# A change to a kernel

A Trainium2 kernel in Tile for eight cores. Each change is traced through the code before it is run; then its result is given, and at the end why.

## The inputs

From the reference program:

~~~python
kernel_name = 'mk_cond_seq_d2_seqx_r4_787b85'
~~~

The reference program's inputs, by name, type and shape, before any split over the cores:

~~~text
x: bfloat16 [2, 1024, 288]
cond_1152: bfloat16 [2, 288]
L0_cond_W_qkv: bfloat16 [288, 864]
L0_cond_b_qkv: bfloat16 [864]
L0_cond_W_proj: bfloat16 [288, 288]
L0_cond_b_proj: bfloat16 [288]
L0_cond_W_fc1: bfloat16 [288, 1152]
L0_cond_b_fc1: bfloat16 [1152]
L0_cond_W_fc2: bfloat16 [1152, 288]
L0_cond_b_fc2: bfloat16 [288]
L0_cond_W_ada: bfloat16 [288, 1728]
L0_cond_b_ada: bfloat16 [1728]
L1_cond_w_adaln: bfloat16 [288, 1728]
L1_cond_b_adaln: bfloat16 [1728]
L1_cond_w_qkv: bfloat16 [288, 864]
L1_cond_b_qkv: bfloat16 [864]
L1_cond_w_proj: bfloat16 [288, 288]
L1_cond_b_proj: bfloat16 [288]
L1_cond_w_gate: bfloat16 [288, 4]
L1_cond_w1: bfloat16 [4, 288, 1152]
L1_cond_b1: bfloat16 [4, 1152]
L1_cond_w2: bfloat16 [4, 1152, 288]
L1_cond_b2: bfloat16 [4, 288]
~~~

## The kernel

This version passes the check below.

~~~python
import concourse.bass as bass
import concourse.tile as tile
from concourse import mybir
from concourse.libnrt import PhysicalAddress, logical_to_physical_core_id
from concourse.masks import make_identity
F32 = mybir.dt.float32
F16 = mybir.dt.float16
BF16 = mybir.dt.bfloat16
ACTF = mybir.ActivationFunctionType
OP = mybir.AluOpType
AX = mybir.AxisListType
PSUM = bass.MemoryType.PSUM
SHIFT = 30.0
DEN_MIN, DEN_MAX = 1e-28, 1e30
QS = 18 ** -0.5
KV_V = 512
KV_W = 512 + 304
GELU = ACTF.Gelu_apprx_tanh
GELU_C = 0.7978845608028654
def input_shard_spec():
    return {"x": ("core_a", ("core_b", "hbm"), None), "cond_1152": ("core_a", None)}
def chip_peers(arm):
    node = arm.node_id_4
    base = arm.logical % 128 - arm.logical % 8
    addr = [PhysicalAddress.from_phys(logical_to_physical_core_id(base + r, node, trn_type="TRN2"))
            for r in range(8)]
    return arm.logical % 8, addr
def kk(k):
    return 97 if k == 2 else 96
def kernel(tc, ins, outs):
    nc = tc.nc
    with tc.tile_pool(name="w", bufs=1) as W, tc.tile_pool(name="act", bufs=1) as A, \
            tc.tile_pool(name="tmp", bufs=3) as T, \
            tc.tile_pool(name="ps_s", bufs=2, space=PSUM) as PS, \
            tc.tile_pool(name="ps_o", bufs=1, space=PSUM) as PO, \
            tc.tile_pool(name="ps_m", bufs=2, space=PSUM) as PM:
        with tc.manual_schedule(engines={mybir.EngineType.PE, mybir.EngineType.Activation, mybir.EngineType.DVE,
                                        mybir.EngineType.Pool}):
            Kernel(tc, nc, ins, outs[0], W, A, T, PS, PO, PM).run()
class Kernel:
    def __init__(self, tc, nc, ins, out, W, A, T, PS, PO, PM):
        self.tc, self.nc, self.ins, self.out = tc, nc, ins, out
        self.W, self.A, self.T, self.PS, self.PO, self.PM = W, A, T, PS, PO, PM
        self.gate_dep = None
        self.last_gelu = None
    def mps(self, dt=F32, n=512):
        return self.PM.tile([128, n], dt, name="ps_m", tag="m")
    def order(self, later, earlier, sync=False):
        self.tc.add_manual_dep(
            later.ins, earlier.ins.name,
            mybir.DependencyInfo(mybir.DependencyClass.Sync if sync else mybir.DependencyClass.NoSync,
                                 mybir.DependencyReason.DATA), reason="order")
    def dma(self, eng, out, in_):
        d = eng.dma_start(out=out, in_=in_)
        if self.gate_dep is not None:
            self.order(d, self.gate_dep, sync=True)
        return d
    def load_aug(self, eng, name, w, b, n, tag=None):
        t = self.W.tile([97, 3, n], BF16, name=name, tag=tag or name)
        self.dma(eng, t[0:96, :, :], w.rearrange("(k p) n -> p k n", p=96))
        self.dma(eng, t[96:97, 2, :], b)
        return t
    def load_qkv(self, l, w, b, engs):
        wr = w.rearrange("(k p) n -> p k n", p=96)
        with self.nc.allow_non_contiguous_dma(reason="16 short runs per bias row"):
            for i in range(2):
                self.dma(engs[1], self.wqk[l][96:97, 2, i, :, :].rearrange("p q (h d) -> p (q h) d", d=32)[:, :, 0:18],
                         b[None, 288 * i:288 * (i + 1)].rearrange("o (h d) -> o h d", d=18))
        self.dma(engs[0], self.qkv_w[l][0:96, :, 0:576], wr[:, :, 0:576])
        self.dma(engs[0], self.qkv_w[l][0:96, :, 576:864], wr[:, :, 576:864])
        self.dma(engs[1], self.qkv_w[l][96:97, 2, 576:864], b[None, 576:864])
    def clear_qk(self, l, eng):
        w = self.wqk[l]
        eng.memset(w[96:97, 2], 0.0)
        for i, v in enumerate((-SHIFT / QS, 1.0)):
            eng.memset(w[96:97, 2, i, :, :].rearrange("p q (h d) -> p (q h) d", d=32)[:, :, 18:19], v)
        eng.memset(w[0:96], 0.0)
    def pad_qk(self, l, engs, parts=(0, 1)):
        w, src = self.wqk[l], self.qkv_w[l]
        for n, (i, q) in enumerate((i, q) for i in parts for q in range(4)):
            engs[n % len(engs)].tensor_copy(
                w[0:96, :, i, q, :].rearrange("p k (h d) -> p k h d", d=32)[:, :, :, 0:18],
                src[0:96, :, i * 288 + q * 72:i * 288 + (q + 1) * 72].rearrange("p k (h d) -> p k h d", d=18))
    def act_set_exp(self):
        p = self.nc.scalar.preload_act_table_set("exp_and_others")
        if self.last_gelu is not None:
            self.order(p, self.last_gelu)
    def ln_stats(self, src):
        nc, T = self.nc, self.T
        st = T.tile([128, 6], F32, name="st", tag="st")
        mv = T.tile([128, 2], F32, name="mv", tag="mv")
        rs = T.tile([128, 1], F32, name="rs", tag="rs")
        nc.vector.bn_stats(st[:], src)
        nc.vector.bn_aggr(mv[:], st[:])
        nc.vector.tensor_scalar(rs[:], mv[:, 1:2], 1e-6, None, OP.add)
        nc.gpsimd.tensor_tensor(rs[:], rs[:], self.mhalf[:], OP.pow)
        return mv, rs
    def ln_stats2(self, x):
        nc, T = self.nc, self.T
        st = T.tile([128, 2, 6], F32, name="st2", tag="st2", bufs=1)
        mv = T.tile([128, 2, 2], F32, name="mv2", tag="mv2", bufs=1)
        rs = T.tile([128, 2], F32, name="rs2", tag="rs2", bufs=1)
        for t in range(2):
            nc.vector.bn_stats(st[:, t, :], x[:, t, :])
        for t in range(2):
            nc.vector.bn_aggr(mv[:, t, :], st[:, t, :])
        nc.vector.tensor_scalar(rs[:], mv[:, :, 1], 1e-6, None, OP.add)
        nc.gpsimd.tensor_tensor(rs[:], rs[:], self.mhalf[:].to_broadcast([128, 2]), OP.pow)
        return [(mv[:, t, :], rs[:, t:t + 1]) for t in range(2)]
    def ln_apply(self, src, xh, mr):
        return self.nc.vector.tensor_scalar(xh, src, mr[0][:, 0:1], mr[1][:], OP.subtract, OP.mult)
    def transposes(self, xh):
        ps = self.PM.tile([96, 3, 128], F16, name="ps_t", tag="m")
        for c in range(3):
            self.nc.tensor.transpose(ps[:, c, :], xh[:, c * 96:(c + 1) * 96], self.ident[:])
        return ps
    def modulate(self, ps, hT, ss, o, act_help):
        nc = self.nc
        for c in range(3):
            if act_help:
                nc.scalar.activation(hT[0:96, c, :], ps[:, c, :], ACTF.Identity,
                                     bias=ss[:, o + c:o + c + 1], scale=ss[:, o + 3 + c:o + 4 + c])
            else:
                nc.vector.tensor_scalar(hT[0:96, c, :], ps[:, c, :],
                                        ss[:, o + 3 + c:o + 4 + c], ss[:, o + c:o + c + 1], OP.mult, OP.add)
    def warm(self, n, pool=None, tag=None):
        ps = pool.tile([128, 512], F32, name="warm", tag=tag) if pool else self.mps()
        for _ in range(n):
            self.nc.tensor.matmul(ps[:], lhsT=self.zero[:, 0:128], rhs=self.zero[:], start=True, stop=True)
    def new_hT(self, name):
        t = self.A.tile([97, 3, 128], F16, name=name)
        self.nc.gpsimd.memset(t[96:97, 2, :], 1.0)
        return t
    def ada_cols(self, l, o, first=False):
        nc = self.nc
        w = self.ada_w[l]
        ss = self.ss[l]
        ps = self.PS.tile([128, 1024], F32, name="s_ps", tag="s") if first else self.mps()
        for jj in range(2):
            j = jj + o // 2
            for c in range(3):
                for k in range(3):
                    nc.tensor.matmul(ps[:, jj * 3 + c:jj * 3 + c + 1],
                                     lhsT=w[0:kk(k), k, j * 288 + c * 96:j * 288 + c * 96 + 128],
                                     rhs=self.sc[0:kk(k), k:k + 1], start=(k == 0), stop=(k == 2))
        nc.vector.tensor_copy(ss[:, o:o + 3], ps[0:96, 0:3])
        nc.vector.tensor_scalar(ss[:, o + 3:o + 6], ps[0:96, 3:6], 1.0, None, OP.add)
    def ada_gate(self, l, j, dt=F32):
        nc = self.nc
        ps = self.PS.tile([128, 512], F32, name="s_ps", tag="s") if (l, j) == (1, 5) else self.mps()
        for k in range(3):
            nc.tensor.matmul(ps[:, 0:288], lhsT=self.scb[0:kk(k), k, :],
                             rhs=self.ada_w[l][0:kk(k), k, j * 288:(j + 1) * 288], start=(k == 0), stop=(k == 2))
        gt = self.W.tile([128, 288], dt, name="g%d_%d" % (l, j), tag="g%d%d" % (l, j))
        nc.vector.tensor_copy(gt[:], ps[:, 0:288])
        return gt
    def k_proj(self, l, t, hT, engs, pool=None, tag=None):
        nc = self.nc
        for p, e in enumerate(engs):
            n = 4 // len(engs)
            ps = pool.tile([128, 512], F32, name="k_ps", tag=tag) if pool else self.mps()
            for k in range(3):
                for i in range(n):
                    nc.tensor.matmul(ps[:, i * 128:(i + 1) * 128], lhsT=self.wqk[l][0:kk(k), k, 1, n * p + i, :],
                                     rhs=hT[0:kk(k), k, :], start=(k == 0 and i == 0), stop=(k == 2),
                                     skip_group_check=True)
            dst = self.kv[l][t][0][:, p * n * 128:(p + 1) * n * 128]
            if e is nc.scalar:
                nc.scalar.copy(dst, ps[:, 0:128 * n])
            else:
                nc.vector.tensor_copy(dst, ps[:, 0:128 * n])
    def v_proj(self, l, t, hT):
        nc = self.nc
        ps = self.mps()
        for k in range(3):
            nc.tensor.matmul(ps[:, 0:288], lhsT=hT[0:kk(k), k, :], rhs=self.qkv_w[l][0:kk(k), k, 576:864],
                             start=(k == 0), stop=(k == 2))
        nc.vector.tensor_copy(self.kv[l][t][0][:, KV_V:].rearrange("p (h d) -> p h d", d=19)[:, :, 0:18],
                              ps[:, 0:288].rearrange("p (h d) -> p h d", d=18))
    def q_proj(self, l, t, hT, act, wide=False, parts=(0, 1)):
        nc = self.nc
        for p in parts:
            ps = self.PS.tile([128, 1024], F32, name="q_ps", tag="s") if wide else self.mps()
            for k in range(3):
                for i in range(2):
                    nc.tensor.matmul(ps[:, i * 128:(i + 1) * 128], lhsT=self.wqk[l][0:kk(k), k, 0, 2 * p + i, :],
                                     rhs=hT[0:kk(k), k, :], start=(k == 0 and i == 0), stop=(k == 2),
                                     skip_group_check=True)
            for j in range(4):
                r = slice(32 * j, 32 * j + 32)
                dst, src = self.qm[t][r, j, 2 * p:2 * p + 2, :], ps[r, 0:256].rearrange("p (q n) -> p q n", n=128)
                if p in act:
                    nc.scalar.copy(dst, src)
                else:
                    nc.vector.tensor_copy(dst, src)
    def exchange(self, l, ts):
        tc = self.tc
        recv = [self.kv[l][t][j] for j in range(1, 4) for t in ts]
        with tc.collective(replica_groups=[list(range(8))], shared_outs=[t[:] for t in recv], sems=4) as cc:
            passed = cc.remote_sem_update_broadcast(cc.sems[3]).ins
            for arm in tc.SwitchCoreId([mybir.EngineType.Pool], n=512):
                r, addr = chip_peers(arm)
                for j in range(1, 4):
                    pa = addr[r - r % 4 + (r - j) % 4]
                    for t in ts:
                        cc.remote_dma(self.kv[l][t][j][:], self.kv[l][t][0][:], remote_sem=cc.sems[j - 1],
                                      pid=pa.pnc, routing_id=pa.rid, dma_engine_mask=0xffff)
            for j in range(1, 4):
                cc.wait_inc(cc.sems[j - 1], 16 * len(ts), acquire=[self.kv[l][t][j][:] for t in ts])
            cc.wait_inc(cc.sems[3], passed.remote_sem_inc(), acquire=[self.kv[l][ts[-1]][3][:]])
    def S(self, u):
        nc = self.nc
        l, qt, halves = self.units[u]
        sp = self.PS.tile([128, 2, 512], F32, name="s_ps", tag="s")
        for i, (q, (j, kt)) in enumerate(halves):
            nc.tensor.matmul(sp[:, i, :], lhsT=self.kv[l][kt][j][:, q * 128:(q + 1) * 128],
                             rhs=self.qm[qt][:, :, q, :], start=True, stop=True)
        pt = self.T.tile([128, 2, 512], BF16, name="pt", tag="pt", bufs=3)
        nc.scalar.activation(pt[:], sp[:], ACTF.Exp, scale=QS)
        self.pts[u] = pt
    def PV(self, u):
        nc = self.nc
        l, qt, halves = self.units[u]
        pt = self.pts.pop(u)
        n = self.seen.get((l, qt), 0)
        if n == 0:
            self.o_ps[l, qt] = self.PO.tile([128, 512], F32, name="o_ps%d" % qt, tag="o%d" % qt)
        o = self.o_ps[l, qt]
        last = None
        for i, (q, (j, kt)) in enumerate(halves):
            for jh in range(4):
                h = 4 * q + jh
                last = nc.tensor.matmul(
                    o[:, h * 19:(h + 1) * 19], lhsT=pt[:, i, jh * 128:(jh + 1) * 128],
                    rhs=self.kv[l][kt][j][:, KV_V + h * 19:KV_V + (h + 1) * 19],
                    start=(n == 0 and jh == 0 and i == 0), stop=(n == 15), skip_group_check=True)
        self.seen[l, qt] = n + 1
        return last
    def range_check(self, l, t):
        nc, T = self.nc, self.T
        den = self.o_ps[l, t][:, 0:304].rearrange("p (h d) -> p h d", d=19)[:, :, 18]
        low = T.tile([128, 16], F32, name="low", tag="low", bufs=2)
        good = T.tile([128, 16], F32, name="good", tag="good", bufs=2)
        cnt = T.tile([128, 1], F16, name="cntg", tag="cntg", bufs=2)
        nc.vector.tensor_scalar(low[:], den, DEN_MIN, None, OP.is_ge)
        nc.vector.scalar_tensor_tensor(good[:], den, DEN_MAX, low[:], OP.is_le, OP.mult)
        with nc.allow_low_precision(reason="a count of at most 16 is exact in fp16"):
            nc.vector.tensor_reduce(cnt[:], good[:], AX.X, OP.add)
        return cnt
    def range_flag(self, cnt):
        nc = self.nc
        ps = self.mps()
        nc.tensor.matmul(ps[:, 0:1], lhsT=self.ones[:], rhs=cnt[:], start=True, stop=True)
        flag = self.T.tile([1, 1], mybir.dt.int32, name="flag", tag="flag", bufs=2)
        nc.vector.tensor_scalar(flag[:], ps[0:1, 0:1], 2047.5, None, OP.is_lt)
        return flag
    def true_max_attention(self, l, t):
        tc, nc, T = self.tc, self.nc, self.T
        o = self.o_ps[l, t]
        sp = self.PS.tile([128, 8, 128], F32, name="s_ps", tag="s")
        pT = self.PM.tile([128, 1024], BF16, name="ps_t", tag="m")
        buf = T.tile([128, 36 * 128], BF16, name="hmall", tag="hmall", bufs=2)
        mx = T.tile([128, 2], F32, name="mx", tag="mx", bufs=1)
        pf, pf2 = buf[:, 0:1024], buf[:, 1024:2048]
        qmf = self.qm[t][:].rearrange("p j q n -> p (j q n)")
        pe, dve, act = self.sems[l, t]
        with tc.tile_critical(name="true_max_%d_%d" % (l, t), sync_engine=mybir.EngineType.PE, no_gpsimd_drain=True):
            E = mybir.EngineType
            engs = [E.PE, E.DVE, E.Activation]
            nc.tensor.matmul(o[:, 0:304], lhsT=self.zero[:, 0:128], rhs=self.zero[:, 0:304],
                             start=True, stop=True, skip_group_check=True)
            with nc.Fori(0, 4, engines=engs) as q, nc.Fori(0, 4, engines=engs) as jh:
                n = q * 4 + jh
                nc.tensor.wait_ge(act, n)
                for i in range(8):
                    mm = nc.tensor.matmul(sp[:, i, :], lhsT=qmf[:, bass.ds((jh * 4 + q) * 128, 128)],
                                          rhs=self.kv[l][i % 2][i // 2][:, bass.ds(q * 128, 128)],
                                          start=(i % 4 == 0), stop=True, skip_group_check=True)
                mm.then_inc(pe, 1)
                nc.vector.wait_ge(pe, n * 3 + 1)
                nc.vector.tensor_reduce(mx[:, 0:1], sp[:], AX.XY, OP.max).then_inc(dve, 1)
                nc.vector.wait_ge(dve, n * 3 + 1)
                nc.vector.tensor_scalar(mx[:, 1:2], mx[:, 0:1], -QS, None, OP.mult).then_inc(dve, 1)
                nc.scalar.wait_ge(dve, n * 3 + 2)
                nc.scalar.activation(pf, sp[:].rearrange("p i n -> p (i n)"), ACTF.Exp, bias=mx[:, 1:2],
                                     scale=QS).then_inc(act, 1)
                nc.tensor.wait_ge(act, n + 1)
                for i in range(8):
                    mm = nc.tensor.transpose(pT[:, i * 128:(i + 1) * 128], pf[:, i * 128:(i + 1) * 128],
                                             self.ident_b[:])
                mm.then_inc(pe, 1)
                nc.vector.wait_ge(pe, n * 3 + 2)
                nc.vector.tensor_copy(pf2, pT[:]).then_inc(dve, 1)
                nc.tensor.wait_ge(dve, n * 3 + 3)
                for i in range(8):
                    mm = nc.tensor.matmul(o[:, bass.ds(n * 19, 19)], lhsT=pf2[:, i * 128:(i + 1) * 128],
                                          rhs=self.kv[l][i % 2][i // 2][:, bass.ds(n * 19 + KV_V, 19)],
                                          start=False, stop=(i == 7), skip_group_check=True)
                mm.then_inc(pe, 1)
    def attn_out(self, l, t, xres, xo, wp):
        nc = self.nc
        osb = self.T.tile([128, 288], F16, name="osb", tag="osb", bufs=2)
        rec = self.T.tile([128, 16], F32, name="rec", tag="rec")
        oT = self.oT[l][t]
        def normalize():
            ov = self.o_ps[l, t][:, 0:304].rearrange("p (h d) -> p h d", d=19)
            nc.vector.reciprocal(rec[:], ov[:, :, 18])
            nc.vector.tensor_tensor(osb[:].rearrange("p (h d) -> p h d", d=18), ov[:, :, 0:18],
                                    rec[:, :, None].to_broadcast([128, 16, 18]), OP.mult)
        def o_transpose():
            nc.vector.tensor_copy(oT[0:96, :, :], self.transposes(osb))
        def project():
            ps = self.mps()
            for k in range(3):
                nc.tensor.matmul(ps[:, 0:288], lhsT=oT[0:kk(k), k, :], rhs=wp()[0:kk(k), k, :],
                                 start=(k == 0), stop=(k == 2))
            nc.vector.tensor_tensor(xo[:], ps[:, 0:288], xres, OP.add)
        normalize()
        cnt = self.range_check(l, t)
        yield "norm", 1
        o_transpose()
        flag = self.range_flag(cnt)
        yield "oT", 1
        project()
        if l == 0:
            yield "project", 0
        E = mybir.EngineType
        bad = nc.values_load(flag[:], engines=[E.PE, E.Activation, E.DVE])
        with self.tc.If(bad > 0):
            self.true_max_attention(l, t)
            normalize()
            o_transpose()
            project()
    def norm_T(self, src, hT, ss, o, gap, label, act_help=False, gap0=0):
        xh = self.T.tile([128, 288], F16, name="xh", tag="xh", bufs=2)
        mr = self.ln_stats(src)
        yield label, gap0
        self.ln_apply(src, xh[:], mr)
        yield label + "A", gap
        self.modulate(self.transposes(xh[:]), hT, ss, o, act_help)
        yield label + "T", 1
    def fc1_group(self, ps, w1, chunks, hT):
        nc = self.nc
        for k in range(3):
            for i, c in enumerate(chunks):
                nc.tensor.matmul(ps[:, i * 128:(i + 1) * 128], lhsT=w1[0:kk(k), k, c * 128:(c + 1) * 128],
                                 rhs=hT[0:kk(k), k, :], start=(k == 0 and i % 4 == 0), stop=(k == 2),
                                 skip_group_check=True)
    def fc2(self, w2, b2, hm, ps):
        nc = self.nc
        nc.tensor.matmul(ps[:, 0:288], lhsT=self.ones[:], rhs=b2[:], start=True, stop=False)
        for c in range(9):
            nc.tensor.matmul(ps[:, 0:288], lhsT=hm[:, c, :], rhs=w2[:, c, :], start=False, stop=(c == 8))
    def chain0(self, t):
        nc, A, T = self.nc, self.A, self.T
        x2 = A.tile([128, 288], F32, name="x2_%d" % t)
        yield from self.attn_out(0, t, self.xt[:, t, :], x2, lambda: self.G["wp0"])
        h2T = self.new_hT("h2T0_%d" % t)
        yield from self.norm_T(x2[:], h2T, self.ss[0], 6, 1, "proj")
        full = T.tile([128, 36, 128], F16, name="hmall", tag="hmall", bufs=2)
        hm = full[:, 0:9, :]
        if t == 0:
            v = full[:, 9:27, :].rearrange("p c n -> p (c n)").bitcast(F32).rearrange("p (c n) -> p c n", n=128)
            th = full[:, 27:36, :]
            for g in range(3):
                r = slice(3 * g, 3 * g + 3)
                ps = self.mps()
                self.fc1_group(ps, self.fc1, range(3 * g, 3 * g + 3), h2T)
                nc.vector.tensor_scalar(hm[:, r, :], ps[:, 0:384].rearrange("p (c n) -> p c n", n=128), 0.5, None,
                                        OP.mult)
                nc.vector.scalar_tensor_tensor(v[:, r, :], hm[:, r, :], 4 * 0.044715, hm[:, r, :], OP.mult, OP.mult)
                nc.vector.scalar_tensor_tensor(v[:, r, :], v[:, r, :], 1.0, hm[:, r, :], OP.add, OP.mult)
                yield "fc1%d" % g, 1
            for g in range(3):
                r = slice(3 * g, 3 * g + 3)
                nc.scalar.activation(th[:, r, :], v[:, r, :], ACTF.Tanh, scale=2 * GELU_C)
                yield "tanh%d" % g, 1
                nc.vector.scalar_tensor_tensor(hm[:, r, :], th[:, r, :], 1.0, hm[:, r, :], OP.add, OP.mult)
        else:
            for g in range(3):
                ps = self.mps()
                self.fc1_group(ps, self.fc1, range(3 * g, 3 * g + 3), h2T)
                self.last_gelu = nc.scalar.activation(hm[:, 3 * g:3 * g + 3, :],
                                                      ps[:, 0:384].rearrange("p (c n) -> p c n", n=128), GELU)
            self.act_set_exp()
        yield "gelu", 1
        ps = self.mps()
        self.fc2(self.w2g, self.b2g, hm, ps)
        x3 = A.tile([128, 288], F32, name="x3_%d" % t)
        nc.vector.tensor_tensor(x3[:], ps[:, 0:288], x2[:], OP.add)
        self.x3[t] = x3
        hT = self.new_hT("hT1_%d" % t)
        yield from self.norm_T(x3[:], hT, self.ss[1], 0, 1, "fc2")
        self.k_proj(1, t, hT, [nc.vector, nc.scalar])
        yield "k", 1
        for step in "vq" if t else "qv":
            if step == "v":
                self.v_proj(1, t, hT)
                self.exchange(1, [t])
            else:
                self.q_proj(1, t, hT, (1,) if t else (0, 1), t == 0)
            yield step, 1
    def gating(self, hT):
        nc, T = self.nc, self.T
        lg = T.tile([128, 4], F32, name="lg", tag="lg")
        ps = self.mps()
        for k in range(3):
            nc.tensor.matmul(ps[:, 0:4], lhsT=hT[0:96, k, :], rhs=self.L1["gate"][:, k, :],
                             start=(k == 0), stop=(k == 2))
        nc.vector.tensor_copy(lg[:], ps[:, 0:4])
        cnt = T.tile([128, 4], F32, name="cnt", tag="cnt")
        cmp = T.tile([128, 4, 4], F32, name="cmp", tag="cmp")
        for j in range(4):
            lj = lg[:, j:j + 1]
            if j > 0:
                nc.vector.tensor_tensor(cmp[:, j, 0:j], lj.to_broadcast([128, j]), lg[:, 0:j], OP.is_gt)
            nc.vector.tensor_tensor(cmp[:, j, j:4], lj.to_broadcast([128, 4 - j]), lg[:, j:4], OP.is_ge)
        nc.vector.tensor_reduce(cnt[:], cmp[:].rearrange("p j e -> p e j"), AX.X, OP.add)
        sel = T.tile([128, 4], F32, name="sel", tag="sel")
        nc.vector.tensor_scalar(sel[:], cnt[:], 2.5, None, OP.is_lt)
        sl = T.tile([128, 4], F32, name="sl", tag="sl")
        nc.vector.tensor_tensor(sl[:], sel[:], lg[:], OP.mult)
        sm = T.tile([128, 1], F32, name="sm", tag="sm")
        nc.vector.tensor_reduce(sm[:], sl[:], AX.X, OP.add)
        d = T.tile([128, 4], F32, name="d", tag="d")
        nc.vector.tensor_scalar(d[:], lg[:], 2.0, sm[:], OP.mult, OP.subtract)
        nc.scalar.activation(d[:], d[:], ACTF.Tanh, scale=0.5)
        nc.vector.tensor_scalar(d[:], d[:], 0.5, 0.5, OP.mult, OP.add)
        cw = T.tile([128, 4], F32, name="cw", tag="cw")
        nc.vector.tensor_tensor(cw[:], d[:], sel[:], OP.mult)
        return cw
    def chain1(self, t, tail):
        nc, A, T, L1 = self.nc, self.A, self.T, self.L1
        x4 = A.tile([128, 288], F32, name="x4_%d" % t)
        yield from self.attn_out(1, t, self.x3[t][:], x4, lambda: self.G["wp1"])
        h2T = self.new_hT("h2T1_%d" % t)
        yield from self.norm_T(x4[:], h2T, self.ss[1], 6, 1 if tail else 2, "proj",
                               gap0=1 if tail else 0)
        hm = T.tile([128, 36, 128], F16, name="hmall", tag="hmall", bufs=2)
        acc = A.tile([128, 288], F32, name="acc%d" % t)
        def out_expert(e):
            pieces = [(0, 288)] if e < 3 else cuts
            for i, (a, b) in enumerate(pieces):
                ps = self.mps()
                for c in range(9):
                    nc.tensor.matmul(ps[:, 0:b - a], lhsT=hm[:, 9 * e + c, :], rhs=L1["w2"][e][:, c, a:b],
                                     start=(c == 0), stop=(c == 8))
                dst = acc[:] if e < 3 else fin[i][:]
                nc.vector.scalar_tensor_tensor(dst, ps[:, 0:b - a], cw[:, e:e + 1], acc[:, a:b], OP.mult, OP.add)
                if e == 3:
                    gather(i, a, b)
        def gather(i, a, b):
            n = b - a
            fall = A.tile([128, 8, n], BF16, name="fall%d%d" % (t, i))
            with self.tc.collective(replica_groups=[list(range(8))], shared_outs=[fall[:]], sems=1) as cc:
                inc = cc.remote_dma_broadcast_einops(fall[:], fin[i][:], remote_sem=cc.sems[0],
                                                     repeat="R p f -> S p R f")
                cc.wait_inc(cc.sems[0], inc, acquire=[fall[:]])
            of = self.out.rearrange("b (r t p) c -> p (b r) t c", t=2, p=128)
            nc.sync.dma_start(out=of[:, :, t, a:b], in_=fall[:])
        def bias2():
            ps = self.PM.tile([128, 128], F16, name="ps_t", tag="m")
            nc.tensor.transpose(ps[:], cwp[:], self.ident[:])
            cwT = T.tile([128, 128], F16, name="cwT", tag="cwT", bufs=1)
            nc.vector.tensor_copy(cwT[:], ps[:])
            return cwT
        def bias2_add(cwT):
            ps = self.mps()
            nc.tensor.matmul(ps[:, 0:288], lhsT=cwT[:], rhs=self.G["b2g"][:], start=True, stop=True)
            nc.vector.tensor_tensor(acc[:], ps[:, 0:288], x4[:], OP.add)
        def group(ps, c0, c1):
            for i, c in enumerate(range(c0, c1)):
                for k in range(3):
                    nc.tensor.matmul(ps[:, i * 128:(i + 1) * 128],
                                     lhsT=L1["w1"][c // 9][0:kk(k), k, (c % 9) * 128:(c % 9 + 1) * 128],
                                     rhs=h2T[0:kk(k), k, :], start=(k == 0 and i % 4 == 0), stop=(k == 2),
                                     skip_group_check=True)
        def gelu(c0, c1, src):
            self.last_gelu = nc.scalar.activation(hm[:, c0:c1, :], src, GELU)
        cw = self.gating(h2T)
        cwp = self.cwp[t]
        nc.vector.tensor_copy(cwp[:, 0:4], cw[:])
        cuts = [(0, 288)]
        fin = [A.tile([128, b - a], BF16, name="fin%d%d" % (t, i)) for i, (a, b) in enumerate(cuts)]
        yield 1
        c = 0
        while c < 36 and not self.attn_done:
            ps = self.mps()
            group(ps, c, c + 4)
            nc.vector.tensor_copy(hm[:, c:c + 4, :], ps[:].rearrange("p (c n) -> p c n", n=128))
            c += 4
            yield 2
        done = 0
        if c:
            gelu(0, c, hm[:, 0:c, :])
        cwT = None
        while done < 4:
            if c < 36:
                n = min(8, 36 - c)
                ps = self.PS.tile([128, 1024], F32, name="s_ps", tag="s")
                group(ps, c, c + n)
                gelu(c, c + n, ps[:, 0:128 * n].rearrange("p (c n) -> p c n", n=128))
                c += n
                if cwT is None:
                    cwT = bias2()
                yield 1
            if 9 * (done + 1) <= c - 8 or c == 36:
                if done == 0:
                    bias2_add(cwT)
                out_expert(done)
                done += 1
                yield 1
    def b2_rows(self, name):
        t = self.W.tile([128, 288], BF16, name=name)
        self.nc.gpsimd.memset(t[:], 0.0)
        return t
    def run(self):
        tc, nc, ins, W, A, T = self.tc, self.nc, self.ins, self.W, self.A, self.T
        p0, p1 = "L0_cond_", "L1_cond_"
        c_col = W.tile([96, 3], BF16, name="c_col")
        xt = self.xt = A.tile([128, 2, 288], BF16, name="xt")
        ada0 = W.tile([97, 3, 1728], BF16, name="ada0", tag="ada")
        self.ada_w = [ada0]
        self.qkv_w = [W.tile([97, 3, 864], BF16, name="qkv%d" % l) for l in range(2)]
        self.wqk = [W.tile([97, 3, 2, 4, 128], BF16, name="wqk%d" % l) for l in range(2)]
        self.ss = [W.tile([96, 12], F32, name="ss%d" % l) for l in range(2)]
        self.zero = W.tile([128, 512], F16, name="zero")
        self.mhalf = W.tile([128, 1], F32, name="mhalf")
        self.sc = W.tile([97, 3], F16, name="sc")
        self.qm = [A.tile([128, 4, 4, 128], F16, name="qm%d" % t) for t in range(2)]
        self.ident = W.tile([128, 128], F16, name="ident")
        wa = ins[p0 + "W_ada"].rearrange("(k p) n -> p k n", p=96)
        nc.sync.dma_start(out=xt[:], in_=ins["x"][0].rearrange("(t p) c -> p t c", p=128))
        with nc.allow_non_contiguous_dma(reason="tiny"):
            nc.gpsimd.dma_start(out=c_col[:], in_=ins["cond_1152"][0].rearrange("(k p) -> p k", p=96))
        nc.scalar.dma_start(out=ada0[0:96, :, 0:608], in_=wa[:, :, 0:608])
        nc.sync.dma_start(out=ada0[96:97, 2, :], in_=ins[p0 + "b_ada"][None, :])
        self.act_set_exp()
        nc.vector.memset(self.zero[:], 0.0)
        self.clear_qk(0, nc.vector)
        nc.vector.memset(self.mhalf[:], -0.5)
        nc.vector.memset(self.sc[:], 1.0)
        make_identity(nc, self.ident[:])
        self.ident_b = W.tile([128, 128], BF16, name="ident_b")
        self.load_qkv(0, ins[p0 + "W_qkv"], ins[p0 + "b_qkv"], [nc.scalar, nc.sync])
        self.warm(10)
        nc.gpsimd.memset(self.qm[0][:], 0.0)
        hT = [self.new_hT("hT0_%d" % t) for t in range(2)]
        xh = [T.tile([128, 288], F16, name="xh", tag="xh", bufs=2) for t in range(2)]
        ex = W.tile([96, 3], F32, name="ex")
        nc.scalar.activation(ex[:], c_col[:], ACTF.Exp, scale=-1.0)
        mr = self.ln_stats2(xt)
        nc.vector.tensor_scalar(ex[:], ex[:], 1.0, None, OP.add)
        nc.vector.reciprocal(ex[:], ex[:])
        nc.vector.tensor_tensor(self.sc[0:96, :], ex[:], c_col[:], OP.mult)
        for t in range(2):
            self.gate_dep = self.ln_apply(xt[:, t, :], xh[t][:], mr[t])
        self.dma(nc.sync, ada0[0:96, :, 608:1728], wa[:, :, 608:1728])
        self.pad_qk(0, [nc.gpsimd], (0,))
        self.ada_cols(0, 0, True)
        pt0 = [self.transposes(xh[t][:]) for t in range(2)]
        for t in range(2):
            self.modulate(pt0[t], hT[t], self.ss[0], 0, t == 1)
        self.pad_qk(0, [nc.vector], (1,))
        nc.gpsimd.memset(self.qm[1][:], 0.0)
        self.cwp = [A.tile([128, 128], F16, name="cwp%d" % t) for t in range(2)]
        for t in range(2):
            nc.gpsimd.memset(self.cwp[t][:], 0.0)
        self.scb = W.tile([97, 3, 128], F16, name="scb")
        nc.gpsimd.tensor_copy(self.scb[:], self.sc[:, :, None].to_broadcast([97, 3, 128]))
        self.kv = [[[A.tile([128, KV_W], F16, name="kv%d_%d_%d" % (l, t, j)) for j in range(4)]
                    for t in range(2)] for l in range(2)]
        for l in range(2):
            for t in range(2):
                nc.gpsimd.memset(self.kv[l][t][0][:, KV_V:], 1.0)
        self.oT = [[A.tile([97, 3, 128], F16, name="oT%d_%d" % (l, t)) for t in range(2)] for l in range(2)]
        self.ones = W.tile([128, 128], F16, name="ones")
        def load_proj(eng, l, w, b):
            t = W.tile([97, 3, 288], BF16, name="proj%d" % l, tag="proj")
            self.dma(eng, t[0:96], w.rearrange("(k p) n -> p k n", p=96))
            self.dma(eng, t[96:97, 2, :], b)
            return t
        proj = [load_proj(nc.sync, 0, ins[p0 + "W_proj"], ins[p0 + "b_proj"][None, :])]
        fc2 = W.tile([128, 9, 288], BF16, name="fc2")
        self.dma(nc.sync, fc2[:], ins[p0 + "W_fc2"].rearrange("(k p) n -> p k n", p=128))
        b2_0 = self.b2_rows("b2_0")
        self.dma(nc.sync, b2_0[0:1, :], ins[p0 + "b_fc2"][None, :])
        L1 = self.L1 = {}
        G = self.G = {}
        self.x3 = [None, None]
        self.w2g = W.tile([128, 9, 288], F16, name="w2g")
        self.b2g = W.tile([128, 288], F16, name="b2g")
        def fold_gate(l, g):
            wp = W.tile([97, 3, 288], F16, name="wp%d" % l)
            for k in range(3):
                n = kk(k)
                nc.gpsimd.tensor_tensor(wp[0:n, k, :], proj[l][0:n, k, :], g[0:n, :], OP.mult)
            return wp
        def hook_load(last):
            self.gate_dep = last
            self.fc1 = self.load_aug(nc.sync, "fc1", ins[p0 + "W_fc1"], ins[p0 + "b_fc1"][None, :], 1152)
            w = W.tile([97, 3, 1728], BF16, name="ada1", tag="ada")
            self.dma(nc.sync, w[0:96], ins[p1 + "w_adaln"].rearrange("(k p) n -> p k n", p=96))
            self.dma(nc.sync, w[96:97, 2, :], ins[p1 + "b_adaln"][None, :])
            self.ada_w.append(w)
            self.clear_qk(1, nc.gpsimd)
            self.load_qkv(1, ins[p1 + "w_qkv"], ins[p1 + "b_qkv"], [nc.sync, nc.sync])
            proj.append(load_proj(nc.sync, 1, ins[p1 + "w_proj"], ins[p1 + "b_proj"][None, :]))
            L1["gate"] = W.tile([96, 3, 4], BF16, name="wgate")
            self.dma(nc.sync, L1["gate"][:], ins[p1 + "w_gate"].rearrange("(k p) n -> p k n", p=96))
            L1["w1"], L1["w2"] = [], []
            self.b2r = self.b2_rows("b2_1")
            self.dma(nc.sync, self.b2r[0:4, :], ins[p1 + "b2"][:, :])
            for e in range(4):
                L1["w1"].append(self.load_aug(nc.sync, "w1_%d" % e, ins[p1 + "w1"][e], ins[p1 + "b1"][e:e + 1], 1152))
                t = W.tile([128, 9, 288], BF16, name="w2_%d" % e)
                self.dma(nc.sync, t[:], ins[p1 + "w2"][e].rearrange("(k p) n -> p k n", p=128))
                L1["w2"].append(t)
        def gate_msa0(last):
            G["wp0"] = fold_gate(0, self.ada_gate(0, 2))
        def gate_mlp0(last):
            g = self.ada_gate(0, 5)
            nc.gpsimd.tensor_tensor(self.b2g[:], b2_0[:], g[:], OP.mult)
            for c in range(9):
                nc.gpsimd.tensor_tensor(self.w2g[:, c, :], fc2[:, c, :], g[:], OP.mult)
        def pad1(last):
            self.pad_qk(1, [nc.gpsimd])
        def gate_msa1(last):
            G["wp1"] = fold_gate(1, self.ada_gate(1, 2))
        def gate_mlp1(last):
            g = self.ada_gate(1, 5, F16)
            G["b2g"] = W.tile([128, 288], F16, name="b2g1")
            nc.vector.tensor_tensor(G["b2g"][:], self.b2r[:], g[:], OP.mult)
            G["g1"] = g
        def fold_w2(e, c0, c1):
            w = L1["w2"][e]
            w16 = w[:].bitcast(F16)
            nc.vector.tensor_tensor(w16[:, c0:c1, :], w[:, c0:c1, :],
                                    G["g1"][:, None, :].to_broadcast([128, c1 - c0, 288]), OP.mult)
            if c1 == 9:
                L1["w2"][e] = w16
        U = self.units = []
        quads = range(4)
        def both(l, qt, k0, k1):
            return [(l, qt, [(q, k0), (q, k1)]) for q in quads]
        def single(l, qt, k):
            return [(l, qt, [(q, k), (q + 1, k)]) for q in (0, 2)]
        U += single(0, 0, (0, 0)) + single(0, 0, (0, 1))
        for j in range(1, 4):
            U += both(0, 0, (j, 0), (j, 1))
        for j in range(4):
            U += both(0, 1, (j, 0), (j, 1))
        U += single(1, 0, (0, 0)) + single(1, 0, (1, 0)) + both(1, 0, (2, 0), (3, 0)) + single(1, 0, (0, 1))
        U += single(1, 1, (0, 0)) + single(1, 0, (1, 1)) + both(1, 0, (2, 1), (3, 1))
        U += single(1, 1, (1, 0)) + both(1, 1, (2, 0), (3, 0)) + both(1, 1, (0, 1), (1, 1)) + both(1, 1, (2, 1), (3, 1))
        self.sems = {(l, t): [tc.alloc_semaphore("true_max_%s_%d_%d" % (n, l, t)) for n in ("pe", "dve", "act")]
                     for l in range(2) for t in range(2)}
        self.pts, self.seen, self.o_ps = {}, {}, {}
        self.attn_done = False
        N = len(U)
        hooks = {1: lambda last: self.ada_cols(0, 6), 2: gate_msa0, 3: gate_mlp0, 4: hook_load,
                 8: lambda last: self.q_proj(0, 1, hT[1], (), parts=(0,)),
                 10: lambda last: self.q_proj(0, 1, hT[1], (), parts=(1,)), 21: pad1, 13: lambda last: self.ada_cols(1, 0),
                 }
        for e in range(4):
            hooks[41 + 2 * e] = lambda last, e=e: fold_w2(e, 0, 5)
            hooks[42 + 2 * e] = lambda last, e=e: fold_w2(e, 5, 9)
        c00, c01 = self.chain0(0), self.chain0(1)
        c10, c11 = self.chain1(0, False), self.chain1(1, True)
        steps = {
            15: [(c00, "norm")], 16: [(c00, "oT")], 17: [(c00, "proj"), (c00, "projA")], 19: [(c00, "projT")],
            20: [(c00, "fc10")], 21: [(c00, "fc11")], 22: [(c00, "fc12"), (c00, "tanh0")], 23: [(c00, "tanh1")],
            24: [(c00, "tanh2")], 25: [(c00, "gelu"), (c00, "fc2"), (c00, "fc2A")], 28: [(c00, "fc2T")],
            30: [(c00, "k")],
            31: [(c01, "norm"), (c00, "q"), (c01, "oT"), (c01, "project"), ("S", 0), (c01, "proj"), (c00, "v"),
                 (c01, "projA")],
            32: [("gelu_set", 0), (gate_msa1, 0), (c01, "projT"), (gate_mlp1, 0)], 33: [(c01, "gelu"), (c01, "fc2"), ("S", 0), (c01, "fc2A")],
            35: [(c01, "fc2T")], 36: [(c01, "k"), (c01, "v")], 37: [(c01, "q")], 45: [(lambda last: self.ada_cols(1, 6), 0)]}
        plan = [[c10, 49, 1]]
        need = {32: 31, 33: 31, 34: 33, 35: 33, 40: 37, 41: 37}
        def gap_of(d):
            return None if d is None else d[1] if isinstance(d, tuple) else d
        def advance(chain, label):
            while next(chain)[0] != label:
                pass
        self.q_proj(0, 0, hT[0], (1,), True)
        self.k_proj(0, 0, hT[0], [nc.vector, nc.scalar])
        self.k_proj(0, 1, hT[1], [nc.vector], self.PO, "o1")
        self.S(0)
        self.S(1)
        self.v_proj(0, 0, hT[0])
        self.v_proj(0, 1, hT[1])
        self.exchange(0, [0, 1])
        for l in range(2):
            for t in range(2):
                nc.gpsimd.memset(self.oT[l][t][:], 1.0)
        nc.gpsimd.memset(self.ones[:], 1.0)
        nc.gpsimd.tensor_copy(self.ident_b[:], self.ident[:])
        ahead = 2
        for u in range(N):
            while ahead < min(N, u + 3) and need.get(ahead, -1) < u:
                self.S(ahead)
                ahead += 1
            last = self.PV(u)
            if u in hooks:
                hooks[u](last)
            for chain, label in steps.get(u, ()):
                if chain is None:
                    self.warm(label, self.PO, "o0")
                elif chain == "gelu_set":
                    nc.scalar.preload_act_table_set("gelu_apprx_tanh_and_others")
                elif chain == "W":
                    self.warm(label)
                elif chain == "WS":
                    self.warm(label, self.PS, "s")
                elif chain == "S":
                    self.S(ahead)
                    ahead += 1
                elif callable(chain):
                    chain(last)
                else:
                    advance(chain, label)
            for st in plan:
                if st[1] <= u < N - 1:
                    for _ in range(st[2]):
                        st[1] = u
                        d = gap_of(next(st[0], None))
                        if d is None:
                            st[1] = N
                            break
                        if d > 1:
                            st[1] = u + d
                            break
            while ahead < min(N, u + 3) and need.get(ahead, u + 1) <= u:
                self.S(ahead)
                ahead += 1
        self.attn_done = True
        rest = [c11, c10]
        while rest:
            d = gap_of(next(rest[0], None))
            if d is None:
                rest.pop(0)
            elif len(rest) > 1:
                for _ in range(d):
                    if next(rest[1], None) is None:
                        rest.pop(1)
                        break
~~~

## The check

Each version is built for the chip and then run in the instruction-level simulator with its race detector on. The run must end, and the outputs must be finite and agree with the reference within bounds. A version can fail by a data race, a semaphore race, a deadlock, NaN or inf, wrong values, a read of memory that it has not written, or a refusal by the build. The simulator fills memory that was never written with NaN and refuses most reads of bytes that still belong to an earlier tile. Tile gives a tile its slot at its first write; tiles of one tag take their slots in the order in which the code first writes them, while other ready work may be reordered; a deadlock over slots is found when the kernel is built.

## Change 1, to the kernel above

~~~diff
--- before.py
+++ after.py
@@ -658,7 +658,7 @@
         self.pts, self.seen, self.o_ps = {}, {}, {}
         self.attn_done = False
         N = len(U)
-        hooks = {1: lambda last: self.ada_cols(0, 6), 2: gate_msa0, 3: gate_mlp0, 4: hook_load,
+        hooks = {1: lambda last: self.ada_cols(0, 6), 3: gate_msa0, 5: gate_mlp0, 6: hook_load,
                  8: lambda last: self.q_proj(0, 1, hT[1], (), parts=(0,)),
                  10: lambda last: self.q_proj(0, 1, hT[1], (), parts=(1,)), 21: pad1, 13: lambda last: self.ada_cols(1, 0),
                  }
~~~

### Trace

1. There is one hunk, the `hooks` dictionary in `run`.
   - `gate_msa0` moves from key 2 to 3. It touches one PM tile of tag "m", `g0_2`, `proj0` (tag "proj") and `wp0`.
   - `gate_mlp0` moves from 3 to 5. It touches one PM tile, `g0_5`, `b2g` and `w2g`, and reads `ada0`, `fc2` and `b2_0`.
   - `hook_load` moves from 4 to 6. It changes `self.gate_dep`, loads all layer 1 weights and `fc1`, and reuses tags "ada" and "proj".
   - Shapes, tile counts and semaphores are untouched.

2. Do keys collide, so that a hook is lost? The keys are now 1, 3, 5, 6, 8, 10, 21, 13, and 41 to 48 from the `for e in range(4)` loop. All are distinct, and `if u in hooks: hooks[u](last)` runs each once. At u=2 and u=4 no hook runs, and `steps` starts at 15. Nothing is dropped.

3. Does the "ada" slot, `bufs=1`, get overwritten before its last reader? Readers of `ada0` are `ada_cols(0, 0, True)` before the loop, `ada_cols(0, 6)` at u=1, `ada_gate(0, 2)` at u=3 and `ada_gate(0, 5)` at u=5. The first write of `ada1` is `self.dma(nc.sync, w[0:96], ...)` at u=6. All old readers come earlier in program order, so the release of `ada0` depends on matmuls already traced and none of them waits on `ada1`. Had `hook_load` stayed at 4, `gate_mlp0` would have followed the reuse; its own move to 6 closes this.

4. The "proj" slot is the same case. `fold_gate(0, ...)` at u=3 is the only reader of `proj[0]`, on Pool. `proj.append(load_proj(nc.sync, 1, ...))` is at u=6, and `fold_gate(1, ...)` reads `proj[1]` at u=32. The order holds.

5. Does any name get read before its hook sets it?
   - `G["wp0"]` is set at u=3; `project()` reads it through `wp()` in chain0's step to "oT"/"project". For `c00` the project matmuls run at u=17, on advancing to "proj".
   - `self.fc1` is set at u=6 and first used for "fc10" at u=20.
   - `w2g` and `b2g` are written at u=5 and read in `fc2` at u=25.
   - `self.ada_w[1]` is appended at u=6; `ada_cols(1, 0)` runs at u=13.
   - `qkv_w[1]` is loaded at u=6 and `pad1` reads it at u=21. `clear_qk(1, nc.gpsimd)` still precedes `load_qkv(1, ...)` inside the hook, so the bias row is not zeroed afterwards.
   - `L1["w2"]` is first folded at u=41.
   All are bound early enough.

6. Does the later gate dependency form a cycle? `self.gate_dep = last` is now PV(6)'s last matmul instead of PV(4)'s. PV(6) reads `pt` of S(6) and `kv[0][*][1]`; neither comes from a layer 1 load. No `self.dma` call lies between u=0 and u=6 that relied on the older value. The first PE consumer of a gated load is `ada_cols(1, 0)` after PV(13), which is behind PV(6) in the queue. There is no backward edge.

7. Does moving a gate behind remote data block it? Units 0 to 3 use j=0; unit 4 uses j=1. At u=2 the `while ahead < min(N, u + 3)` loop issues S(4) before PV(2), so even the old `gate_msa0` sat behind received data. The incoming data come from `self.exchange(0, [0, 1])` before the loop, whose sources are `k_proj` and `v_proj` outputs. No peer's send in this exchange needs a gate, so the cores cannot wait in a ring.

8. PM tag "m", two slots: u=1 takes one tile, u=3 one, u=5 one, then `q_proj` at u=8 and 10. Each is read only by the DVE copy that follows, such as `nc.vector.tensor_copy(gt[:], ps[:, 0:288])`, and no tile is held across another allocation. Banks are recycled in the same sequence as before. The PS rotation is unaffected, since `ada_gate(0, ...)` uses `self.mps()`.

9. Pool order: `wp0` products at u=3, nine `w2g` products at u=5, then the memsets of `clear_qk` and `b2_rows` at u=6. Inputs `fc2` and `b2_0` are loaded before the loop, and no Pool instruction there waits on a later one. The operands are SBUF only; `g` is copied out of PSUM by DVE.

10. Values: the same matmuls and products on the same operands, only placed later. Space is unchanged, because no tile is added and tags keep their sizes.

11. No fault is found. The riskiest access is the `ada1` load into the slot of `ada0`; hook keys 5 and then 6 keep the last `ada0` reader ahead of it. The change delays work by one or two units and should pass.

Verdict before the run: it passes the check (chance of passing: 96 in 100).

### Result

The version passed the check.

## Why change 1 passed

A near version deadlocked:

~~~text
concourse.bass_interp.DeadlockException: Deadlock detected!
Tile ada1_3538 (needed by I-3539, InstDMACopy from kernel.py::54) is waiting for a slot of tag 'ada' of pool 'w' (bufs=1); all of that tag's slots are held by ada0_116.
If the tiles on a line above must be live at the same time, raise bufs= for their tag or give some of them another tag.
Core 0, ins I-3705, InstMatmult from kernel.py::143 deadlocked waiting for instruction I-3539, InstDMACopy from kernel.py::54 to complete in instruction I-3705
Core 0, ins I-3706, InstMatmult from kernel.py::143 deadlocked waiting for instruction I-3539, InstDMACopy from kernel.py::54 to complete in instruction I-3706
[cut]
~~~

From that version to this one:

~~~diff
--- before.py
+++ after.py
@@ -659,5 +659,5 @@
         self.attn_done = False
         N = len(U)
-        hooks = {14: lambda last: self.ada_cols(0, 6), 2: gate_msa0, 4: gate_mlp0, 5: hook_load,
+        hooks = {1: lambda last: self.ada_cols(0, 6), 3: gate_msa0, 5: gate_mlp0, 6: hook_load,
                  8: lambda last: self.q_proj(0, 1, hT[1], (), parts=(0,)),
                  10: lambda last: self.q_proj(0, 1, hT[1], (), parts=(1,)), 21: pad1, 13: lambda last: self.ada_cols(1, 0),
~~~

The tag "ada" in pool `W` has `bufs=1`, so `ada1` can take its slot only after every read of `ada0` is done. The fragile place is therefore `hook_load`, which writes `ada1` with `self.dma(nc.sync, w[0:96], ...)`. Every reader of `ada0` must stand ahead of whatever waits for that load.

In this version the readers inside the loop are `ada_cols(0, 6)` at u=1, `ada_gate(0, 2)` at u=3 and `ada_gate(0, 5)` at u=5. `hook_load` follows at 6, and the first reader of `ada1`, `ada_cols(1, 0)`, comes at 13. No edge points backward.

The near version put `ada_cols(0, 6)` at 14, with `hook_load` at 5 and `ada_cols(1, 0)` at 13. PE is under `manual_schedule`, so its matmuls keep the written order. The matmuls of u=13 need the `ada1` load, the load needs the slot, and the slot is held until the u=14 matmuls read `ada0`. Those stand behind the u=13 matmuls on PE.

The message names this: `ada1_3538` waits for a slot held by `ada0_116`, and matmuls I-3705 and I-3706 wait for the copy I-3539. That the two matmuls belong to `ada_cols(1, 0)` is likely; the message does not name the function. The deciding rule, one slot for the tag, freed only after its holder's last access, with PE held to the written order, fits the code's `bufs=1`, its `manual_schedule` and the message.

On a chip. No chip run of this version is shown, and a pass in the simulator leaves that open.

The trace in hindsight. The forecast was right. Step 3 decided it: it listed the `ada0` readers at u=1, 3 and 5 before the write at 6. It showed the order for the whole slot, including `ada_cols(0, 6)`, the reader that the near version misplaced.

The aside in step 3 is too strict: with `gate_mlp0` already moved to 5, leaving `hook_load` at 4 would have put that reader after the first write of `ada1` only in the written order; it would still stand ahead of `ada_cols(1, 0)` at 13 on PE, so the `ada1` load would have waited for it and no edge would point backward. Step 8 is inexact in saying that each tile is read only by "the DVE copy that follows": the tile of `ada_cols` is read by a `tensor_copy` and a `tensor_scalar`, and each `q_proj` tile by four copies. All of these are on DVE and come before the next allocation, so the conclusion of step 8 stands.

Steps 4, 5 and 6 hold on recount. The pass settles the doubts about cycles in steps 6 and 7.

To carry over. When a hook that loads a new tile into a `bufs=1` tag or a reader of the old tile is moved, list every reader of the old tile and check that each precedes the first in-order reader of the new tile.
